# A change to a kernel

A Trainium2 kernel in raw Bass. Each change is traced through the code before it is run; then its result is given, and at the end why.

## The inputs

From the reference program:

~~~python
kernel_name = 'mk_decoder_preln_d1_seqx_r8_9d40ed'
~~~

The reference program's inputs, by name, type and shape:

~~~text
x: float32 [4, 512, 128]
ctx_1024: float32 [4, 77, 128]
L0_attn_w_norm_in: float32 [128]
L0_attn_conv_w: float32 [128, 4]
L0_attn_conv_b: float32 [128]
L0_attn_wq: float32 [128, 512]
L0_attn_wk: float32 [128, 512]
L0_attn_wv: float32 [128, 1024]
L0_attn_w_out: float32 [1024, 128]
L0_attn_w_spike: float32 [128, 512]
L0_attn_w_au: float32 [128, 64]
L0_attn_b_au: float32 [64]
L0_attn_w_ad: float32 [64, 512]
L0_attn_b_ad: float32 [512]
L0_attn_alpha_spike: float32 [1, 8, 64]
L0_attn_w_beta: float32 [128, 8]
L0_attn_b_beta: float32 [8]
L0_attn_beta_spike: float32 [1, 8, 64]
L0_attn_w_hn: float32 [8, 128]
L0_attn_w_u1: float32 [128, 64]
L0_attn_b_u1: float32 [64]
L0_attn_w_u2: float32 [64, 128]
L0_attn_b_u2: float32 [128]
L0_attn_w_ffn: float32 [128]
L0_attn_w_ff1: float32 [128, 512]
L0_attn_w_ff3: float32 [128, 512]
L0_attn_w_ff2: float32 [512, 128]
L0_xattn_Wq: float32 [128, 1024]
L0_xattn_bq: float32 [1024]
L0_xattn_Wk: float32 [128, 1024]
L0_xattn_bk: float32 [1024]
L0_xattn_Wv: float32 [128, 1024]
L0_xattn_bv: float32 [1024]
L0_xattn_Wo: float32 [1024, 128]
L0_xattn_bo: float32 [128]
L0_xattn_ln_gamma: float32 [128]
L0_xattn_ln_beta: float32 [128]
L0_ffn_k0: bool [256, 512]
L0_ffn_k1: bool [512, 512]
L0_ffn_k2: bool [512, 128]
L0_ffn_s0: float32 []
L0_ffn_s1: float32 []
L0_ffn_s2: float32 []
~~~

## The kernel

This version passes the check below. Parts that the changes do not touch are left out, as marked.

~~~python
from contextlib import ExitStack
import concourse.bass as bass
from concourse import mybir
P = 128
F32 = mybir.dt.float32
U32 = mybir.dt.uint32
U8 = mybir.dt.uint8
ACT = mybir.ActivationFunctionType
ALU = mybir.AluOpType
AX = mybir.AxisListType
VEC = {}
_at = 0
# ... lines 13 to 18 left out
NVEC = _at
def decoder_kernel(nc, x, ctx_in, vec_in, wq, wk, w_spike, wv, w_out, w_au, w_ad, w_beta, w_u1, w_u2,
                   w_ff1, w_ff3, w_ff2, Wq, Wk, Wv, Wo, k0, k1, k2, out):
    B, T, D = x.shape
    TOK = B * T
    NT = TOK // P
    DK, DV = 64, 128
    HP = wq.shape[1] // P
    C = 64
    NC = T // C
    LEVELS = 6
# ... lines 30 to 33 left out
    S = ctx_in.shape[1]
# ... lines 35 to 37 left out
    with ctx:
        def sb(name, shape, dt=F32):
            return ctx.enter_context(nc.sbuf_tensor(name, shape, dt))
        def sem(name):
            return ctx.enter_context(nc.semaphore(name))
        banks = ctx.enter_context(nc.psum_tensor("banks", [P, 8 * 512], F32))
        bank = [banks[:, 512 * i:512 * i + 512] for i in range(8)]
# ... lines 45 to 47 left out
        aT, bT = gates[:, 0], gates[:, 1]
        zT = sb("zT", [P, TOK])
        hT = sb("hT", [P, TOK])
        wv_sb = sb("wv_sb", [P, HP, 2, DV])
# ... lines 52 to 54 left out
        bdones = sb("bdones", [P, P])
# ... lines 56 to 76 left out
        wad_sb = region([HP, P])
        wbeta_rep = region([HP, 2, DK])
        bspike_bd = region([HP, P])
        auT_all = region([TOK])
# ... lines 81 to 83 left out
        NQK = 2 * HP
        GROUPS = 4
        ROWS = P // GROUPS
        NPAIR = T // P
# ... lines 88 to 108 left out
        half = sb("half", [P, NT])
# ... lines 110 to 147 left out
        bc_mm, qk_ok = sem("bc_mm"), sem("qk_ok")
        charged, fired = sem("charged"), sem("fired")
        NQ_ALL = NQK * NPAIR
# ... lines 151 to 158 left out
        def charge(ve, t):
# ... lines 160 to 162 left out
            ve.scalar_tensor_tensor(mem[:, :, t], neg_mem, -0.9, mem[:, :, t], ALU.mult, ALU.add).then_inc(charged, 1)
# ... lines 164 to 178 left out
        W = C // 2
        beta_ring = spare_region([2, HP, TOK // NC])
        EA = spare_region([3, LEVELS + 1, HP, C])
        spk = spare_region([2, B * C])
        zal = spare_region([B * C])
        used[0] = h0_at
        al0 = region([B * C])
        be0 = region([B * C])
        Z = region([LEVELS - 1, HP, C])
        X = region([HP, C])
        assert used[0] <= au_at
        used[0] = au_at
        KS = region([2, HP, C])
# ... lines 192 to 195 left out
        XT = region([2, HP, C])
        assert used[0] <= wqk_at
        used[0] = wqk_at
        KSn = region([2, HP, C])
        res = region([HP, DV])
        assert used[0] <= sq_at
        used[0] = sq_at
        KQ = region([4, 2, HP, C])
# ... lines 204 to 206 left out
        U = region([HP, DV])
        On = region([HP, DV])
        used[0] = prologue_end
        late_mask = region([LEVELS, W])
        eye = region([C])
        ms = mom[:, 0:4, 0:HP]
        def paired(k):
# ... lines 214 to 220 stand in the diff
        zeroed, cleared = sem("zeroed"), sem("cleared")
        folded = sem("folded")
        kq_ok = sem("kq_ok")
# ... lines 224 to 229 left out
        e_ok = sem("e_ok")
        x_init = sem("x_init")
        x0_mm, x0_ok = sem("x0_mm"), sem("x0_ok")
        z_mm, z_ok = sem("z_mm"), sem("z_ok")
        x_mm, x_ok = sem("x_mm"), sem("x_ok")
        xt_mm, xt_ok = sem("xt_mm"), sem("xt_ok")
        ksn_mm, ksn_ok = sem("ksn_mm"), sem("ksn_ok")
        res_mm, res_ok = sem("res_mm"), sem("res_ok")
        u_mm, u_ok = sem("u_mm"), sem("u_ok")
# ... lines 239 to 244 stand in the diff
        s_dec, s_mm, s_ok = sem("s_dec"), sem("s_mm"), sem("s_ok")
        yout_mm, yout_ok = sem("yout_mm"), sem("yout_ok")
        ROUNDS = NC * B
        NKQ = LEVELS + 1
        NKS = LEVELS
        NTOT = LEVELS - 1
        NINV = LEVELS - 1
        NX = NINV - 1
        NZERO = 6
        NFOLD = LEVELS + 1
        head_rows = [slice(C * par, C * par + C) for par in range(2)]
        def first_half(t, l):
            return t.rearrange("p a (j s t) -> p a j s t", s=2, t=1 << l)[:, :, :, 0, :]
# ... lines 258 to 272 stand in the diff
                self.it, self.b = it, it % B
                self.tok = slice(self.b * T + c * C, self.b * T + c * C + C)
                self.c = c
                self.two, self.three, self.four = it % 2, it % 3, it % 4
                self.chunk = slice(self.b * C, self.b * C + C)
        class Gate:
            def __init__(self, n):
                self.n, self.c, self.hp, self.two = n, n // HP, n % HP, n % 2
            def tokens(self, t):
                return t.rearrange("p (b t) -> p b t", b=B)[:, :, self.c * C:self.c * C + C]
        def by_chunk(t):
            return t.rearrange("p (b t) -> p b t", b=B)
        GATES = NC * HP
        QUARTER = C // HP
# ... lines 287 to 296 left out
        with nc.Block() as block:
            @block.sync
            def _(sp):
# ... lines 300 to 316 left out
            def _(gp):
# ... lines 318 to 321 left out
                gp.memset(half[:, :], -0.5).then_inc(consts, 1)
                gp.memset(h0T[:, :, 0:PAD], 0.0).then_inc(consts, 1)
                gp.memset(mean_w[:, :], 1.0 / D).then_inc(consts, 1)
                gp.memset(bdones[:, :], 1.0).then_inc(consts, 1)
# ... lines 326 to 339 left out
                def scales(first, n, done):
                    cols = slice(first * B, (first + n) * B)
                    gp.wait_ge(mean_ok, first + n)
                    gp.wait_ge(ss_ok, first + n)
# ... lines 344 to 346 left out
                    gp.tensor_tensor(inv_std[:, cols], spread_eps[:, cols], half[:, cols], ALU.pow).then_inc(st, 1)
                    gp.wait_ge(st, done + 2)
                    gp.tensor_tensor(total[:, cols], square_sum[:, cols], inv_std[:, cols], ALU.mult).then_inc(st, 1)
                    gp.wait_ge(st, done + 3)
                    gp.tensor_tensor(total[:, cols], total[:, cols], inv_std[:, cols], ALU.mult).then_inc(st, 1)
# ... lines 352 to 355 left out
                    gp.tensor_tensor(r2[:, cols], spread_eps[:, cols], half[:, cols], ALU.pow).then_inc(st, 1)
                    gp.wait_ge(st, done + 6)
                    gp.tensor_tensor(rr[:, cols], inv_std[:, cols], r2[:, cols], ALU.mult).then_inc(st, 1)
                    gp.wait_ge(st, done + 7)
                    gp.tensor_tensor(bh[:, cols], neg_mean[:, cols], rr[:, cols], ALU.mult).then_inc(std_ok, 1)
                    gp.tensor_tensor(bz[:, cols], neg_mean[:, cols], inv_std[:, cols], ALU.mult).then_inc(std_ok, 1)
# ... lines 362 to 365 left out
                gp.wait_ge(masks, 2 + 3 * LEVELS)
                gp.memset(wad_sb[R:P], 0.0).then_inc(padded, 1)
                gp.wait_ge(padded, 1)
                gp.memset(auT_all[R:P], 0.0).then_inc(padded, 1)
# ... lines 370 to 373 left out
                for par in range(2):
                    gp.tensor_copy(pick[:, ROWS + par:ROWS + par + 1], bdones[:, C * par:C * par + 1]).then_inc(pick_ok, 1)
# ... lines 376 to 378 left out
                gp.memset(EA, 0.0).then_inc(cleared, 1)
                gp.wait_ge(cleared, 1)
                gp.wait_ge(folded, NFOLD)
                for slot in range(3):
                    gp.tensor_copy(EA[:, slot, 0], eye.unsqueeze(1).broadcast_to([P, HP, C])).then_inc(zeroed, 1)
                gp.wait_ge(h_ok, NPAIR)
                gp.memset(Z, 0.0).then_inc(zeroed, 1)
# ... lines 386 to 389 left out
                def keys(n):
                    if n.it >= 2:
                        gp.wait_ge(ksn_mm, n.it - 1)
                    gp.wait_ge(beta_ok, (n.c + 1) * HP)
                    gp.wait_ge(qk_ok, NQK * (n.c // 2 + 1))
                    gp.tensor_tensor(KS[:, n.two], kT[:, :, n.tok], beta_ring[:, n.c % 2, :, n.chunk], ALU.mult)\
                        .then_inc(keys_ok, 1)
                def products(n):
# ... lines 398 to 401 left out
                    gp.wait_ge(alpha_ok, (n.c + 1) * HP)
                    a = aT[:, :, n.tok].rearrange("p a (j s) -> p a j s", s=2)
                    gp.tensor_tensor(tot_of[1], a[:, :, :, 0], a[:, :, :, 1], ALU.mult).then_inc(tot_ok, 1)
# ... lines 405 to 412 left out
                    gp.tensor_tensor(decay[:, n.b, :], tot_of[NTOT][:, :, 0], tot_of[NTOT][:, :, 1],
                                     ALU.mult).then_inc(dec_ok, 1)
                def root(n):
                    gp.wait_ge(o_sq, n.it + 1)
                    gp.tensor_tensor(ms[:, 0, :], ms[:, 0, :], ms[:, 3, :], ALU.add).then_inc(ms_ok, 1)
# ... lines 418 to 427 left out
            def _(ve):
                def row_sums(k):
                    ve.wait_ge(x_loaded[k], 16)
                    ve.tensor_reduce(of_pair(total, k), x_in(k), AX.X, ALU.add).then_inc(sum_done, 1)
                    ve.wait_ge(sum_done, k + 1)
                    ve.tensor_scalar(of_pair(neg_mean, k), of_pair(total, k), -1.0 / D, None, ALU.mult).then_inc(mean_ok, 1)
# ... lines 434 to 437 left out
                def keep_au(k):
                    ve.wait_ge(au_sg, k + 1)
                    ve.scalar_tensor_tensor(in_pair(auT, k), by_batch(bank[AU_BANK][0:R, :]), v("b_au", 0, R),
                                            by_batch(au_sig[:, k % 2]), ALU.add, ALU.mult).then_inc(au_ok, 1)
# ... lines 442 to 446 left out
                def invert(n):
# ... lines 448 to 450 left out
                    ve.tensor_scalar(nrm_e, nrm, 1e-6, None, ALU.add).then_inc(nrm_add, 1)
                    ve.wait_ge(nrm_add, n + 1)
                    ve.reciprocal(nrm_e, nrm_e).then_inc(nrm_inv, 1)
                def scale(k, j):
                    ve.wait_ge(bc_mm, 2 * k + j // GROUPS + 1)
                    ve.wait_ge(raw_ok, k * NQK + j + 1)
                    ve.tensor_tensor(qk_dst(j, k), qk_dst(j, k), by_batch(bank[spread_bank(k, j % GROUPS)]), ALU.mult)\
                        .then_inc(qk_ok, 1)
# ... lines 459 to 461 left out
                def scale_key(n):
                    ve.wait_ge(alpha_ok, (n.c + 1) * HP)
# ... lines 464 to 467 left out
                def scale_query(n):
                    ve.tensor_tensor(KQ[:, n.four, 1], qT[:, :, n.tok], aT[:, :, n.tok], ALU.mult).then_inc(kq_ok, 1)
                def prefix(n, l):
                    ve.wait_ge(lvl_mm, n.it * LEVELS + l + 1)
# ... lines 472 to 481 left out
                    ve.tensor_tensor(second, second, by, ALU.mult).then_inc(kq_ok, 1)
                def suffix(n, l):
                    first = first_half(KS[:, n.two], l)
                    ve.wait_ge(lvl_mm, n.it * LEVELS + l + 1)
# ... lines 486 to 492 left out
                    ve.tensor_tensor(first, first, by, ALU.mult).then_inc(ks_ok, 1)
                def diagonal(n):
# ... lines 495 to 497 left out
                    ve.tensor_tensor(EA[:, n.three, LEVELS], diag_out, eye.unsqueeze(1).broadcast_to([P, HP, C]), ALU.mult)\
                        .then_inc(aq_ok, 1)
                    ve.wait_ge(aq_ok, n.it + 1)
                def keep(n, l):
                    late = late_mask[:, l].rearrange("p (j t) -> p j t", t=1 << l).bitcast(U32).unsqueeze(1).unsqueeze(1)\
                        .broadcast_to([P, 2, HP, W >> l, 1 << l])
                    pair = EA[:, n.three].rearrange("p e a t -> p e (a t)")[:, l:LEVELS + 1:LEVELS - l]
                    kept = pair.rearrange("p x (a j s t) -> p x a j s t", a=HP, s=2, t=1 << l)[:, :, :, :, 1]
                    if l:
                        ve.wait_ge(e_ok, n.it * LEVELS + l)
                    ve.copy_predicated(kept, late, level_out(l).rearrange("p a x j t -> p x a j t")).then_inc(e_ok, 1)
# ... lines 509 to 515 stand in the diff
                    ve.tensor_tensor(at_, at_, packed(psXT, l), ALU.add).then_inc(xt_ok, 1)
                def update(n, half):
                    ve.wait_ge(s_dec, n.it + 1)
                    ve.wait_ge(s_mm, n.it + 1)
                    heads = slice(2 * half, 2 * half + 2)
                    ve.tensor_tensor(state[:, n.b, heads, :], state[:, n.b, heads, :], value_out[:, heads], ALU.add)\
                        .then_inc(s_ok, 1)
                def spikes(g):
                    ve.wait_ge(fired, (g.c + 1) * C + 1)
                    if g.n >= 2:
                        ve.wait_ge(beta_mm, g.n - 1)
                    ve.tensor_scalar(by_chunk(spk[:, g.two]), g.tokens(aT[:, g.hp]), 1.0, None, ALU.is_gt)\
                        .then_inc(spk_ok, 1)
                def drive(g):
                    ve.wait_ge(ab_mm, g.n + 1)
                    ve.wait_ge(spk_ok, g.n + 1)
                    if g.n:
                        ve.wait_ge(al0_ok, g.n)
                    ve.scalar_tensor_tensor(zal, spk[:, g.two], v("alpha_spike", g.hp), psG[:, 0:B * C],
# ... lines 535 to 548 stand in the diff
                        ve.tensor_scalar(wout_sb[:, h, :], wout_sb[:, h, :], v("w_hn", h), None, ALU.mult)\
                            .then_inc(wout_ok, 1)
                def spike(t, h):
# ... lines 552 to 555 left out
                def body(prev, cur, nxt, aft, aft2, gate, gate_old, scan, ramp):
                    for l in range(1, NINV + 1):
# ... lines 558 to 562 left out
                        spike(scan, h)
                        if nxt and l < NINV:
                            add_x(nxt, l)
# ... lines 566 to 571 stand in the diff
                        spike(scan, h + 3)
                        if aft:
                            suffix(aft, l)
                        spike(scan, h + 4)
                        if aft:
                            keep(aft, l)
                        spike(scan, h + 5)
                        if l == 1 and gate:
                            spikes(gate)
                        if l == 2 and gate_old:
# ... lines 582 to 597 stand in the diff
                    spike(scan, 6 * NINV + 1)
# ... lines 599 to 604 stand in the diff
                    row_sums(k)
                ve.memset(neg_mem, 0.0).then_inc(fired, 1)
                ve.wait_ge(vec_in_ok, 16)
# ... lines 608 to 611 left out
                for hp in range(HP):
                    ve.tensor_scalar(bspike_bd[:, hp, :], bdones[:, :], v("beta_spike", hp), None, ALU.mult)\
                        .then_inc(gate_w, 1)
                ve.wait_ge(masks, 2 + 3 * LEVELS)
                for l in range(LEVELS):
                    halves = mask[:, l, :].rearrange("p (x j s t) -> p x j s t", x=2, s=2, t=1 << l)[:, :, :, 1, :]
                    ve.tensor_tensor(late_mask[:, l].rearrange("p (j t) -> p j t", t=1 << l), halves[:, 0], halves[:, 1],
                                     ALU.add).then_inc(folded, 1)
                ve.wait_ge(eye_ok, 1)
                ve.tensor_tensor(eye, ident[:, 0:C], ident[:, C:2 * C], ALU.add).then_inc(folded, 1)
                ve.wait_ge(folded, NFOLD)
                first = [Gate(g) for g in range(HP)]
# ... lines 624 to 675 left out
            def _(pe):
# ... lines 677 to 683 left out
                def turn_z(k):
                    pe.wait_ge(zn_ok, k + 1)
                    pe.wait_ge(qk_ok, NQK)
# ... lines 687 to 702 left out
                def drive_in(n):
                    pe.wait_ge(h_ok, n // HP + 1)
                    if n >= HP:
                        pe.wait_ge(qk_ok, NQK)
# ... lines 707 to 727 left out
                def sum_squares(k, h):
# ... lines 729 to 735 left out
                    for g, rows in enumerate(group_rows):
                        last = pe.matmul(bank[SS_BANK][rows, :], pick[:, at:at + ROWS], sq_buf[:, GROUPS * h + g, :],
                                         start=k <= 1 and h == 0, stop=k in (0, NPAIR - 1) and h == 1, skip_group_check=True)
                    last.then_inc(ss_mm, 1)
                def spread_norm(k, h):
# ... lines 741 to 748 left out
                    pe.wait_ge(sq_ok, NQ_ALL if k else NQK)
                    if k or h:
                        pe.wait_ge(qk_ok, k * NQK + GROUPS * h)
                    at = DK * norm_row(k, h)
                    for g, rows in enumerate(group_rows):
# ... lines 754 to 760 stand in the diff
                        pe.wait_ge(folded, NFOLD)
                        pe.wait_ge(sd_ok, NSD)
                        pe.wait_ge(qk_ok, NQK)
                    pe.wait_ge(kq_ok, n.it * NKQ + l + 1)
                    if l == 0:
                        pe.wait_ge(keys_ok, n.it + 1)
                    else:
                        pe.wait_ge(ks_ok, n.it * NKS + l)
                    if n.it or l:
# ... lines 770 to 792 stand in the diff
                    if n.it >= 2:
                        pe.wait_ge(s_ok, (n.it - 1) * 2)
                        pe.wait_ge(s_mm, n.it - 1)
                    for head in crossed:
                        (rows, hp), (to, a) = from_head(*head), to_time(*head)
                        last = pe.matmul(ksn_out[to, a], KS[rows, n.two, hp], eye[rows], start=True, stop=True)
                    last.then_inc(ksn_mm, 1)
                def make_z(n, l):
                    pe.wait_ge(e_ok, n.it * LEVELS + l + 1)
                    if n.it == 0 and l == 1:
                        pe.wait_ge(qk_ok, NQ_ALL)
                    if l == 1:
# ... lines 805 to 832 stand in the diff
                    pe.wait_ge(ksn_ok, min(n.it + 2, ROUNDS))
# ... lines 834 to 855 stand in the diff
                    if swap:
                        pe.wait_ge(o_half, n.it + 1)
                    elif n.it:
                        pe.wait_ge(yout_ok, n.it * 2)
                    for s in range(2):
                        for par in range(2):
                            hp = 2 * ((par + swap) % 2) + s
                            (rows, hp), (to, a) = from_head(par, hp), to_time(par, hp)
# ... lines 864 to 869 stand in the diff
                        pe.wait_ge(au_ok, NPAIR)
# ... lines 871 to 878 stand in the diff
                    if g.n == 0:
                        pe.wait_ge(gate_w, 1 + HP)
                    pe.matmul(psG[:, 0:B * C], wbeta_rep[:, g.hp].rearrange("p a b -> p (a b)"), g.tokens(hT[:, :]),
                              start=True, stop=False, skip_group_check=True)
                    pe.matmul(psG[:, 0:B * C], bspike_bd[:, g.hp, :], spk[:, g.two],
                              start=False, stop=True, skip_group_check=True).then_inc(beta_mm, 1)
                def read_chunk(n):
# ... lines 886 to 902 stand in the diff
                    pe.wait_ge(on_ok, n.it + 1)
                    for a in range(HP):
                        last = pe.transpose(turned[:, a, :], On[:, a, :], ident[:, :])
                    last.then_inc(yout_mm, 1)
                def body(prev, cur, nxt, aft, aft2, gate, gate_old, scan, ramp):
                    for l in range(1, NINV + 1):
# ... lines 909 to 914 left out
                        if nxt:
                            make_z(nxt, l)
                        if l == 1 and gate_old:
                            beta_sums(gate_old)
                        if l == 2 and nxt:
                            turn_ks(nxt)
                        if cur:
# ... lines 922 to 925 left out
                            if l == 5:
                                read_state(cur, 0)
                                write_state(cur)
# ... lines 929 to 944 stand in the diff
                        read_chunk(cur)
                    if aft2:
                        level(aft2, 0)
                first = [Gate(g) for g in range(HP)]
                pe.wait_ge(eye_ok, 1)
                for _ in range(7):
# ... lines 951 to 968 left out
                project(6, 2)
                sum_squares(0, 0)
# ... lines 971 to 987 stand in the diff
                beta_sums(first[2])
# ... lines 989 to 994 stand in the diff
                project(21, 4)
                sum_squares(2, 1)
# ... lines 997 to 1006 left out
            def _(ac):
# ... lines 1008 to 1043 left out
                def keep_z(k):
                    ac.wait_ge(zn_mm, k + 1)
                    ac.copy(in_pair(zT[:, :], k), by_batch(bank[6 + k % 2])).then_inc(zT_ok, 1)
# ... lines 1047 to 1051 left out
                def keep_drive(n):
                    ac.wait_ge(sd_mm, n + 1)
                    ac.mul(in_pair(aT[:, n % HP], n // HP), by_batch(bank[drive_bank(n)]), 2.0).then_inc(sd_ok, 1)
# ... lines 1055 to 1059 left out
                def keep_qk(n, count=1):
                    for m in range(n, n + count):
# ... lines 1062 to 1065 left out
                        ac.copy(qk_dst(j, k), by_batch(bank[project_bank(m)])).then_inc(raw_ok, 1)
# ... lines 1067 to 1069 left out
                def norm_root(n):
                    ac.wait_ge(ss_mm, (2, 2 * NPAIR)[n])
                    if n:
                        ac.wait_ge(nrm_add, n)
# ... lines 1074 to 1080 stand in the diff
                        ac.wait_ge(cleared, 2)
# ... lines 1082 to 1088 stand in the diff
                def keep_ks(n):
                    ac.wait_ge(ksn_mm, n.it + 1)
                    ac.copy(KSn[:, n.two], ksn_out).then_inc(ksn_ok, 1)
# ... lines 1092 to 1098 left out
                def keep_res(n):
                    ac.wait_ge(res_mm, n.it + 1)
                    ac.copy(res, value_out).then_inc(res_ok, 1)
                def keep_u(n):
                    ac.wait_ge(u_mm, n.it + 1)
                    ac.copy(U, value_out).then_inc(u_ok, 1)
# ... lines 1105 to 1119 left out
                def soft_alpha(g):
                    ac.wait_ge(zal_ok, g.n + 1)
                    if g.n:
                        ac.wait_ge(alpha_ok, g.n)
                    ac.activation(al0, zal, ACT.Sigmoid, bias=v("b_ad", g.hp)).then_inc(al0_ok, 1)
                def soft_beta(g):
                    ac.wait_ge(beta_mm, g.n + 1)
                    if g.n:
                        ac.wait_ge(beta_ok, g.n)
                    ac.activation(be0, psG[:, 0:B * C], ACT.Sigmoid, bias=v("b_beta", g.hp)).then_inc(be0_ok, 1)
# ... lines 1130 to 1168 left out
                first = [Gate(g) for g in range(HP)]
# ... lines 1170 to 1255 left out
        sq, cen, gate, y1, n0, x1, n1 = [region([T]) for _ in range(7)]
# ... lines 1257 to 1296 left out
        with nc.Block() as block:
            @block.sync
            def _(sp):
# ... lines 1300 to 1323 left out
            def _(gp):
                gp.memset(KB, 0.0).then_inc(kb_zero, 1)
                gp.wait_ge(tw, TW_SIGN)
                gp.tensor_scalar(w0_sb, k0_sb, 2.0, -1.0, ALU.mult, ALU.add).then_inc(signs, 1)
                gp.tensor_scalar(w1_sb, k1_sb, 2.0, -1.0, ALU.mult, ALU.add).then_inc(signs, 1)
                gp.tensor_scalar(w2_sb, k2_sb, 2.0, -1.0, ALU.mult, ALU.add).then_inc(signs, 1)
                gp.wait_ge(signs, 3)
                gp.tensor_tensor(w0_sb[:, 0], w0_sb[:, 0], w0_sb[:, 1], ALU.subtract).then_inc(signs, 1)
                gp.tensor_scalar(s0x2, v("s0"), 2.0, None, ALU.mult).then_inc(signs, 1)
                gp.tensor_scalar(s1x2, v("s1"), 2.0, None, ALU.mult).then_inc(signs, 1)
                gp.tensor_tensor(centre_w, ident[:, :], mean_w[:, :], ALU.subtract).then_inc(signs, 1)
                def root(b, k):
                    gp.wait_ge(n_eps, b * NORMS + k + 1)
                    gp.tensor_tensor(stat[:, 1], stat[:, 0], half[:, 0:NTB], ALU.pow).then_inc(n_rs, 1)
# ... lines 1338 to 1350 left out
            def _(pe):
# ... lines 1352 to 1408 left out
                def feed_forward(b):
# ... lines 1410 to 1420 left out
                    for f in range(FT):
                        pe.wait_ge(ff_ok, b * FT + f + 1)
                        pe.matmul(bank[0][:, :], wff2_sb[:, f, :], FH[:, f, :], start=f == 0, stop=False,
                                  skip_group_check=True)
# ... lines 1425 to 1470 left out
                def weigh(b, n):
# ... lines 1472 to 1478 left out
                    for h in range(XH):
                        a, par = h // 2, h % 2
# ... lines 1481 to 1607 left out
            def _(ac):
# ... lines 1609 to 1612 left out
                def keep_centred(b, k):
# ... lines 1614 to 1620 left out
                    ac.copy(cen, bank[2][:, :]).then_inc(cen_out, 1)
# ... lines 1622 to 1624 left out
                def front_gate(b):
# ... lines 1626 to 1628 left out
                    ac.activation(gate, bank[5][:, :], ACT.Sigmoid, bias=v("b_u2")).then_inc(gate_ok, 1)
# ... lines 1630 to 1653 left out
                def keep_values(b):
                    ac.wait_ge(vb_mm, b + 1)
                    for j in range(2):
                        ac.copy(VB[:, j * 512:(j + 1) * 512], (bank[2], bank[7])[j][0:S, :]).then_inc(vb_ok, 1)
# ... lines 1658 to 1675 left out
                def keep_row(b):
# ... lines 1677 to 1679 left out
                    ac.copy(y_t, bank[3][:, :]).then_inc(row_out, 1)
                ac.wait_ge(kb_zero, 1)
                for b in range(B + 1):
# ... lines 1683 to 1685 left out
                    if b == 0:
                        ac.wait_ge(ctx_mm, 1)
                        ac.copy(ctxT, bank[0][:, 0:B * S].rearrange("p (b s) -> p b s", b=B)).then_inc(ctx_ok, 1)
# ... lines 1689 to 1702 left out
                    if now:
                        if b:
                            ac.wait_ge(vb_mm, b)
                        ac.copy(cb, ctxT[:, b]).then_inc(cb_ok, 1)
# ... lines 1707 to 1737 left out
            def _(ve):
                def factors(b, k):
                    ve.wait_ge(n_mm, b * NORMS + k + 1)
                    ve.tensor_scalar(stat[:, 0], bank[3][:, 0:NTB], EPS[k], None, ALU.add).then_inc(n_eps, 1)
# ... lines 1742 to 1744 left out
                def front_act(b):
                    ve.wait_ge(u1_sig, b + 1)
                    ve.scalar_tensor_tensor(u1_act, bank[5][0:R, :], v("b_u1", 0, R), u1_gate,
                                            ALU.add, ALU.mult).then_inc(u1_ok, 1)
                def front_y1(b):
                    ve.wait_ge(gate_ok, b + 1)
                    ve.wait_ge(at_mm, b + 1)
                    ve.tensor_tensor(gate, gate, bank[4][:, :], ALU.mult).then_inc(gated, 1)
                    ve.wait_ge(gated, b + 1)
                    ve.tensor_tensor(y1, gate, zT[:, row(b)], ALU.add).then_inc(y1_ok, 1)
                def add_attention(b):
                    ve.wait_ge(wo_mm, b + 1)
                    ve.scalar_tensor_tensor(ao, bank[0][:, :], v("bo"), n1, ALU.add, ALU.add).then_inc(wo_ok, 1)
                def after_attention(b):
# ... lines 1759 to 1764 left out
                    ve.scalar_tensor_tensor(x2, n2, v("ln_beta"), x1, ALU.add, ALU.add).then_inc(x2_ok, 1)
                    factors(b, 3)
                    ve.tensor_tensor(n3, cen, bank[3][:, :], ALU.mult).then_inc(n_out, 1)
                def feed_forward(b):
                    factors(b, 0)
                    ve.scalar_tensor_tensor(n0, y1, v("w_ffn"), bank[3][:, :], ALU.mult, ALU.mult).then_inc(n_out, 1)
# ... lines 1771 to 1780 left out
                def less_max(b, n):
# ... lines 1782 to 1784 left out
                    for j, (a0, na) in enumerate(NP3):
                        heads = slice(2 * a0, 2 * (a0 + na))
                        ps = bank[4 + j][:, 0:2 * na * S].rearrange("p (h s) -> p h s", s=S)
# ... lines 1788 to 1842 left out
def pack_vectors(a, np):
    rows = {
        "conv_w": a["L0_attn_conv_w"], "conv_b": a["L0_attn_conv_b"][:, None],
        "w_norm": a["L0_attn_w_norm_in"][:, None], "b_ad": a["L0_attn_b_ad"].reshape(-1, P).T,
        "alpha_spike": a["L0_attn_alpha_spike"].reshape(-1, P).T,
        "beta_spike": a["L0_attn_beta_spike"].reshape(-1, P).T,
        "b_au": a["L0_attn_b_au"][:, None], "b_u1": a["L0_attn_b_u1"][:, None],
# ... lines 1850 to 1858 left out
    packed = np.zeros((P, NVEC), np.float32)
# ... lines 1860 to 1883 left out
~~~

## The check

Each version is built for the chip and then run in the instruction-level simulator with its race detector on. The run must end, and the outputs must be finite and agree with the reference within bounds. A version can fail by a data race, a semaphore race, a deadlock, NaN or inf, wrong values, a read of memory that it has not written, or a refusal by the build. The simulator fills memory that was never written with NaN and refuses most reads of bytes that still belong to an earlier tile.

## Change 1, to the kernel above

~~~diff
--- before.py
+++ after.py
@@ -214,7 +214,9 @@
             return banks[:, k * 512:(k + 2) * 512].rearrange("p (a n) -> p a n", a=HP)
         psL, psR = paired(0), paired(2)
         psG = bank[5]
-        psZX, psXT = bank[6], bank[7]
+        psZX = paired(6)
+        psZX_half = psZX[:, :, 0:W]
+        psXT = psG[:, B * C:B * C + HP * W].rearrange("p (a n) -> p a n", a=HP)
         diag_out, level_at = psL[:, :, 0:C], psL[:, :, C:2 * C]
         value_out, ksn_out = psR[:, :, 0:DV], psR[:, :, DV:DV + C]
         o_out = turned = bank[4].rearrange("p (a n) -> p a n", a=HP)
@@ -239,6 +241,7 @@
         o_half, o_old = sem("o_half"), sem("o_old")
         spk_ok = sem("spk_ok")
         ab_mm, zal_ok, al0_ok, alpha_ok = sem("ab_mm"), sem("zal_ok"), sem("al0_ok"), sem("alpha_ok")
+        count_mm = sem("count_mm")
         beta_mm, be0_ok, beta_ok = sem("beta_mm"), sem("be0_ok"), sem("beta_ok")
         o_mm, o_sq = sem("o_mm"), sem("o_sq")
         ms_ok, rr_ok, on_ok = sem("ms_ok"), sem("rr_ok"), sem("on_ok")
@@ -258,15 +261,38 @@
         def second_half(t, l):
             return t.rearrange("p a (j s t) -> p a j s t", s=2, t=1 << l)[:, :, :, 1, :]
         def packed(ps, l):
-            return ps[:, 0:HP * W].rearrange("p (a j t) -> p a j t", a=HP, t=1 << l)
+            return ps.rearrange("p a (j t) -> p a j t", t=1 << l)
         def level_out(l):
             return level_at.rearrange("p a (x j t) -> p a x j t", x=2, t=1 << l)
-        x0_out = psZX[:, 0:HP * C].rearrange("p (a t) -> p a t", a=HP)
+        x0_out = psZX[:, :, 0:C]
+        def counts(g):
+            if g.n <= HP:
+                return psG[:, B * C:2 * B * C]
+            return psL[:, 0:2, 2 * C:4 * C]
+        def counts_as(g, t):
+            return t if g.n <= HP else t.rearrange("p (a n) -> p a n", a=2)
+        def counts_by_chunk(g):
+            if g.n <= HP:
+                return by_chunk(counts(g))
+            return counts(g).rearrange("p a (x t) -> p a x t", x=2)
+        def by_chunk_as(g, t):
+            return t if g.n <= HP else t.rearrange("p (a x) t -> p a x t", x=2)
+        straight = [(par, 2 * t + s) for par in range(2) for t in range(2) for s in range(2)]
         crossed = [(par, 2 * ((par + swap) % 2) + s) for s in range(2) for swap in range(2) for par in range(2)]
         def from_head(par, hp):
             return head_rows[par], hp
         def to_time(par, hp):
             return head_rows[hp // 2], 2 * par + hp % 2
+        def at_level(par, hp):
+            return head_rows[hp // 2], 2 * par + (hp // 2 + hp) % 2
+        def at_x(par, hp):
+            return head_rows[hp // 2], 2 * (hp % 2) + par
+        def at_z(par, hp):
+            return head_rows[hp % 2], 2 * (hp // 2) + par
+        def at_xt(par, hp):
+            return head_rows[hp % 2], 2 * ((hp // 2 + hp) % 2) + par
+        def at_res(par, hp):
+            return head_rows[hp % 2], 2 * par + hp // 2
         class Round:
             def __init__(self, it):
                 c = it // B
@@ -509,7 +535,7 @@
                 def add_x(n, l):
                     ve.wait_ge(x_mm, n.it * NX + l)
                     at_ = first_half(X, l)
-                    ve.tensor_tensor(at_, at_, packed(psZX, l), ALU.add).then_inc(x_ok, 1)
+                    ve.tensor_tensor(at_, at_, packed(psZX_half, l), ALU.add).then_inc(x_ok, 1)
                 def add_xt(n, l):
                     ve.wait_ge(xt_mm, n.it * NINV + l)
                     at_ = second_half(XT[:, n.two], l)
@@ -535,14 +561,15 @@
                                             ALU.mult, ALU.add).then_inc(zal_ok, 1)
                 def alpha(g):
                     ve.wait_ge(al0_ok, g.n + 1)
-                    ve.scalar_tensor_tensor(g.tokens(aT[:, g.hp]), by_chunk(psG[:, B * C:2 * B * C]), 0.0, by_chunk(al0),
-                                            ALU.is_equal, ALU.max).then_inc(alpha_ok, 1)
+                    ve.wait_ge(count_mm, g.n + 1)
+                    ve.scalar_tensor_tensor(by_chunk_as(g, g.tokens(aT[:, g.hp])), counts_by_chunk(g), 0.0,
+                                            by_chunk_as(g, by_chunk(al0)), ALU.is_equal, ALU.max).then_inc(alpha_ok, 1)
                 def beta(g):
                     ve.wait_ge(be0_ok, g.n + 1)
                     if g.c >= 2:
                         ve.wait_ge(keys_ok, (g.c - 1) * B)
-                    ve.scalar_tensor_tensor(beta_ring[:, g.c % 2, g.hp], psG[:, B * C:2 * B * C], 0.0, be0,
-                                            ALU.is_gt, ALU.mult).then_inc(beta_ok, 1)
+                    ve.scalar_tensor_tensor(counts_as(g, beta_ring[:, g.c % 2, g.hp]), counts(g), 0.0,
+                                            counts_as(g, be0), ALU.is_gt, ALU.mult).then_inc(beta_ok, 1)
                 def scale_out():
                     ve.wait_ge(wout_ld, 16)
                     for h in range(2 * HP):
@@ -566,6 +593,8 @@
                         spike(scan, h + 1)
                         if nxt:
                             add_xt(nxt, l)
+                        if l == 4 and gate:
+                            drive(gate)
                         spike(scan, h + 2)
                         if aft:
                             prefix(aft, l)
@@ -582,16 +611,12 @@
                             beta(gate_old)
                         if l == 3 and aft2:
                             scale_key(aft2)
-                        if l == 4 and gate:
-                            drive(gate)
                         if l == 4 and aft2:
                             scale_query(aft2)
                     spike(scan, 6 * NINV)
                     if cur:
                         update(cur, 0)
                         update(cur, 1)
-                    if gate:
-                        alpha(gate)
                     if aft2:
                         prefix(aft2, 0)
                         suffix(aft2, 0)
@@ -599,6 +624,8 @@
                     if aft2:
                         diagonal(aft2)
                         keep(aft2, 0)
+                    if gate:
+                        alpha(gate)
                     if cur and cur.it == ROUNDS - 2:
                         scale_out()
                 for k in range(NPAIR):
@@ -754,7 +781,11 @@
                         last = pe.matmul(bank[spread_bank(k, g)][:, :], spread[rows, at:at + 2 * DK],
                                          nrm_e[rows, :], start=True, stop=True)
                     last.then_inc(bc_mm, 1)
-                def level(n, l):
+                def level(n, l, gate=None, gate_old=None):
+                    if l == 1 and gate_old:
+                        pe.wait_ge(alpha_ok, gate_old.n + 1)
+                    if l == 3 and gate_old:
+                        pe.wait_ge(beta_ok, gate_old.n + 1)
                     if n.it == 0 and l == 0:
                         pe.wait_ge(zeroed, NZERO)
                         pe.wait_ge(cleared, 2)
@@ -770,23 +801,24 @@
                         pe.wait_ge(e_ok, n.it * LEVELS + l)
                     if l == 0:
                         for head in crossed:
-                            (rows, hp), (to, a) = from_head(*head), to_time(*head)
+                            (rows, hp), (to, a) = from_head(*head), at_level(*head)
                             pe.matmul(diag_out[to, a], KS[rows, n.two, hp], qT[rows, hp, n.tok],
                                       start=True, stop=True)
                     late = KQ[:, n.four].rearrange("p x a (j s t) -> p a x j s t", s=2, t=1 << l)[:, :, :, :, 1, :]
                     for head in crossed:
-                        (rows, hp), (to, a) = from_head(*head), to_time(*head)
+                        (rows, hp), (to, a) = from_head(*head), at_level(*head)
                         last = pe.matmul(level_out(l)[to, a], KS[rows, n.two, hp], late[rows, hp],
                                          start=True, stop=True)
                     last.then_inc(lvl_mm, 1)
                 def turn_start(n):
                     if n.it == 0:
                         pe.wait_ge(sd_ok, NSD)
+                        pe.wait_ge(qk_ok, NQ_ALL)
                     pe.wait_ge(x_init, n.it + 1)
                     pe.wait_ge(x_ok, n.it * NX)
-                    for hp in range(HP):
-                        for rows in head_rows:
-                            last = pe.matmul(x0_out[rows, hp], XT[rows, n.two, hp], eye[rows], start=True, stop=True)
+                    for head in crossed:
+                        (rows, a), (to, q) = at_xt(*head), at_x(*head)
+                        last = pe.matmul(x0_out[to, q], XT[rows, n.two, a], eye[rows], start=True, stop=True)
                     last.then_inc(x0_mm, 1)
                 def turn_ks(n):
                     pe.wait_ge(ks_ok, (n.it + 1) * NKS)
@@ -805,28 +837,32 @@
                         pe.wait_ge(x0_ok, n.it + 1)
                     else:
                         pe.wait_ge(x_ok, n.it * NX + l - 1)
-                    for hp in range(HP):
-                        for rows in head_rows:
-                            last = pe.matmul(packed(psZX, l)[rows, hp], EA[rows, n.three, l, hp], first_half(X, l)[rows, hp],
-                                             start=True, stop=True)
+                    for head in crossed:
+                        (rows, a), (_, q), (to, z) = at_level(*head), at_x(*head), at_z(*head)
+                        last = pe.matmul(packed(psZX_half, l)[to, z], EA[rows, n.three, l, a], first_half(X, l)[rows, q],
+                                         start=True, stop=True)
                     last.then_inc(z_mm, 1)
                 def make_x(n, l):
                     pe.wait_ge(z_ok, n.it * NINV + l)
                     if l >= 2:
                         pe.wait_ge(xt_ok, n.it * NINV + l - 1)
-                    for hp in range(HP):
-                        for rows in head_rows:
-                            last = pe.matmul(packed(psZX, l)[rows, hp], XT[rows, n.two, hp],
-                                             first_half(Z[:, l - 1], l)[rows, hp], start=True, stop=True)
+                    for head in crossed:
+                        (rows, a), (_, z), (to, q) = at_xt(*head), at_z(*head), at_x(*head)
+                        last = pe.matmul(packed(psZX_half, l)[to, q], XT[rows, n.two, a],
+                                         first_half(Z[:, l - 1], l)[rows, z], start=True, stop=True)
                     last.then_inc(x_mm, 1)
-                def make_xt(n, l):
+                def make_xt(n, l, gate, gate_old):
+                    if l == 1 and gate_old:
+                        pe.wait_ge(be0_ok, gate_old.n + 1)
+                    if l == 5 and gate:
+                        pe.wait_ge(zal_ok, gate.n + 1)
                     pe.wait_ge(z_ok, n.it * NINV + l)
                     if n.it or l >= 2:
                         pe.wait_ge(xt_ok, n.it * NINV + l - 1)
-                    for hp in range(HP):
-                        for rows in head_rows:
-                            last = pe.matmul(packed(psXT, l)[rows, hp], Z[rows, l - 1, hp],
-                                             second_half(XT[:, n.two], l)[rows, hp], start=True, stop=True)
+                    for head in straight:
+                        (rows, a), (_, z) = at_xt(*head), at_z(*head)
+                        last = pe.matmul(packed(psXT, l)[rows, a], Z[rows, l - 1, z],
+                                         second_half(XT[:, n.two], l)[rows, a], start=True, stop=True)
                     last.then_inc(xt_mm, 1)
                 def values(n):
                     pe.wait_ge(s_ok, n.it * 2)
@@ -834,22 +870,22 @@
                     for par in range(2):
                         for half, to in enumerate(head_rows):
                             pe.matmul(value_out[to, 2 * par:2 * par + 2], hT[:, n.tok],
-                                      wv_sb[:, 2 * half:2 * half + 2, par, :], start=True, stop=False,
+                                      wv_sb[:, half:HP:2, par, :], start=True, stop=False,
                                       skip_group_check=True)
                 def correct(n):
                     pe.wait_ge(kq_ok, (n.it + 1) * NKQ)
                     for head in crossed:
-                        (rows, hp), (to, a) = from_head(*head), to_time(*head)
+                        (rows, hp), (to, a) = from_head(*head), at_res(*head)
                         last = pe.matmul(value_out[to, a], KQ[rows, n.four, 0, hp],
                                          state[rows, n.b, hp, :], start=False, stop=True, skip_group_check=True)
                     last.then_inc(res_mm, 1)
                 def solve(n):
                     pe.wait_ge(res_ok, n.it + 1)
                     pe.wait_ge(xt_ok, (n.it + 1) * NINV)
-                    for hp in range(HP):
-                        for rows in head_rows:
-                            last = pe.matmul(value_out[rows, hp], XT[rows, n.two, hp], res[rows, hp, :],
-                                             start=True, stop=True)
+                    for head in crossed:
+                        (rows, a), (_, r), (to, q) = at_xt(*head), at_res(*head), at_x(*head)
+                        last = pe.matmul(value_out[to, q], XT[rows, n.two, a], res[rows, r, :],
+                                         start=True, stop=True)
                     last.then_inc(u_mm, 1)
                 def read_state(n, swap):
                     pe.wait_ge(kq_ok, (n.it + 1) * NKQ)
@@ -864,6 +900,13 @@
                             last = pe.matmul(o_out[to, a], KQ[rows, n.four, 1, hp], state[rows, n.b, hp, :],
                                              start=s == 0 and not swap, stop=False, skip_group_check=True)
                     last.then_inc(o_old if swap else o_half, 1)
+                def spike_counts(g, aft=None):
+                    if aft:
+                        pe.wait_ge(e_ok, aft.it * LEVELS + 4)
+                    if g.n:
+                        pe.wait_ge(beta_ok, g.n)
+                    pe.wait_ge(spk_ok, g.n + 1)
+                    pe.matmul(counts(g), bdones[:, :], counts_as(g, spk[:, g.two]), start=True, stop=True).then_inc(count_mm, 1)
                 def spike_sums(g):
                     pe.wait_ge(spk_ok, g.n + 1)
                     if g.n == 0:
@@ -871,8 +914,7 @@
                         pe.wait_ge(padded, 2)
                     if g.n:
                         pe.wait_ge(beta_ok, g.n)
-                    pe.matmul(psG[:, 0:B * C], wad_sb[:, g.hp, :], g.tokens(auT_all), start=True, stop=True)
-                    pe.matmul(psG[:, B * C:2 * B * C], bdones[:, :], spk[:, g.two], start=True, stop=True)\
+                    pe.matmul(psG[:, 0:B * C], wad_sb[:, g.hp, :], g.tokens(auT_all), start=True, stop=True)\
                         .then_inc(ab_mm, 1)
                 def beta_sums(g):
                     pe.wait_ge(alpha_ok, g.n + 1)
@@ -886,17 +928,17 @@
                     pe.wait_ge(e_ok, (n.it + 1) * LEVELS)
                     pe.wait_ge(o_old, n.it + 1)
                     pe.wait_ge(u_ok, n.it + 1)
-                    for hp in range(HP):
-                        for rows in head_rows:
-                            last = pe.matmul(o_out[rows, hp], EA[rows, n.three, LEVELS, hp], U[rows, hp, :],
-                                             start=False, stop=True, skip_group_check=True)
+                    for head in straight:
+                        (rows, o), (_, a), (_, q) = to_time(*head), at_level(*head), at_x(*head)
+                        last = pe.matmul(o_out[rows, o], EA[rows, n.three, LEVELS, a], U[rows, q, :],
+                                         start=False, stop=True, skip_group_check=True)
                     last.then_inc(o_mm, 1)
                 def write_state(n):
                     pe.wait_ge(ksn_ok, n.it + 1)
                     pe.wait_ge(u_ok, n.it + 1)
                     for head in crossed:
-                        (to, hp), (rows, a) = from_head(*head), to_time(*head)
-                        last = pe.matmul(value_out[to, hp], KSn[rows, n.two, a], U[rows, a, :],
+                        (to, hp), (rows, a), (_, q) = from_head(*head), to_time(*head), at_x(*head)
+                        last = pe.matmul(value_out[to, hp], KSn[rows, n.two, a], U[rows, q, :],
                                          start=True, stop=True)
                     last.then_inc(s_mm, 1)
                 def turn_out(n):
@@ -929,16 +971,20 @@
                                 read_state(cur, 1)
                         if nxt and l < NINV:
                             make_x(nxt, l)
+                        if l == 4 and gate and gate.n <= HP:
+                            spike_counts(gate)
+                        if l == 4 and gate:
+                            spike_sums(gate)
                         if nxt:
-                            make_xt(nxt, l)
+                            make_xt(nxt, l, gate, gate_old)
+                        if l == 4 and gate and gate.n > HP:
+                            spike_counts(gate, aft)
                         if aft:
-                            level(aft, l)
+                            level(aft, l, gate, gate_old)
                         if l == 3 and cur:
                             correct(cur)
                         if l == 3 and prev:
                             turn_out(prev)
-                        if l == 3 and gate:
-                            spike_sums(gate)
                     if aft:
                         turn_start(aft)
                     if cur:
@@ -971,17 +1017,20 @@
                 gate_in(3)
                 sum_squares(0, 1)
                 project(8, 2)
+                spike_counts(first[0])
                 spike_sums(first[0])
                 project(10, 1)
                 spread_norm(0, 0)
                 beta_sums(first[0])
                 project(11, 2)
+                spike_counts(first[1])
                 spike_sums(first[1])
                 spread_norm(0, 1)
                 project(13, 1)
                 beta_sums(first[1])
                 sum_squares(1, 0)
                 project(14, 2)
+                spike_counts(first[2])
                 spike_sums(first[2])
                 turn_z(0)
                 turn_z(1)
@@ -989,6 +1038,7 @@
                 sum_squares(1, 1)
                 turn_z(2)
                 turn_z(3)
+                spike_counts(first[3])
                 spike_sums(first[3])
                 project(16, 5)
                 sum_squares(2, 0)
@@ -1074,7 +1124,7 @@
                     ac.activation(nrm, bank[SS_BANK][:, :], ACT.Sqrt).then_inc(nrm_ok, 1)
                 def copy_z(n, l):
                     ac.wait_ge(z_mm, n.it * NINV + l)
-                    ac.copy(first_half(Z[:, l - 1], l), packed(psZX, l)).then_inc(z_ok, 1)
+                    ac.copy(first_half(Z[:, l - 1], l), packed(psZX_half, l)).then_inc(z_ok, 1)
                 def start_xt(n):
                     if n.it == 0:
                         ac.wait_ge(zeroed, NZERO)
@@ -1082,7 +1132,11 @@
                     ac.wait_ge(e_ok, n.it * LEVELS + 1)
                     if n.it >= 2:
                         ac.wait_ge(u_mm, n.it - 1)
-                    ac.copy(XT[:, n.two], EA[:, n.three, 0]).then_inc(x_init, 1)
+                    a = EA[:, n.three, 0].rearrange("p (r s) t -> p s r t", s=2)
+                    ac.copy(XT[:, n.two, 0:2], a[:, 0])
+                    for rows, other in (head_rows, head_rows[::-1]):
+                        last = ac.copy(XT[other, n.two, 2:4], a[rows, 1])
+                    last.then_inc(x_init, 1)
                 def copy_start(n):
                     ac.wait_ge(x0_mm, n.it + 1)
                     ac.copy(X, x0_out).then_inc(x0_ok, 1)
~~~

### Trace

1. The hunks in order.
- PSUM views: `psZX` becomes banks 6 and 7, and `psXT` moves to bank 5 columns 256 to 383.
- A new semaphore `count_mm`.
- Slot maps `at_level`, `at_x`, `at_z`, `at_xt`, `at_res`, plus `counts(g)`, which is bank 5 for `g.n <= HP` and bank 0 otherwise.
- VectorE: `add_x`, `alpha` and `beta` views change; `drive` moves earlier in l=4; `alpha` moves after `keep(aft2, 0)`.
- TensorE: new waits in `level`, `turn_start` and `make_xt`; new slots in `make_z`, `make_x`, `solve`, `values`, `correct`, `read_chunk` and `write_state`.
- TensorE also gets `spike_counts`, split out of `spike_sums`, and both now run at l=4 or in the prologue.
- ScalarE: `copy_z` takes the new view, and `start_xt` becomes three copies.

2. Shapes. `counts_as` splits B*C into a=2 to match `psL[:, 0:2, 2*C:4*C]`, which is [P, 2, 128], so B is 4. The splits "(a x) t" and "a (x t)" with x=2 then fit. Bank 5 holds 512 columns: drive or beta sums at 0 to 255, early counts at 256 to 511, `psXT` at 256 to 383. Slots 0 and 1 of `psL` are both in bank 0, so late counts fill columns 128 to 255 and 384 to 511, beside diag and level data at 0 to 127 of each slot. One matmul, one bank: legal.

3. Does `start_xt` send each head to its `at_xt` place? `at_level` gives rows hp//2 and slot 2*par+s, with s=(hp//2+hp)%2. For hp=0 and 3, s=0 and hp%2 equals hp//2, so the rows stay; `XT[:, n.two, 0:2] = a[:, 0]` puts them in slot par. For hp=1 and 2, s=1 and the rows swap; `(head_rows, head_rows[::-1])` copies 0:64 to 64:128 and back, into slots 2+par. This matches `at_xt` for all eight heads.

4. Only the last of those copies increments `x_init`. Are the first two ordered for `turn_start`? The Trainium skill gives ScalarE a strict FIFO queue and fires an engine-attached increment on completion. The last copy is behind the others on that queue. `x_init` still rises by one per round, agreeing with `pe.wait_ge(x_init, n.it + 1)`. The three destinations are disjoint.

5. Contraction rows of each matmul.
- `turn_start`: XT rows hp%2 against `eye[rows]`.
- `make_z`: EA rows hp//2, X rows hp//2.
- `make_x` and `make_xt`: XT and Z both on hp%2.
- `solve`: XT and res on hp%2.
- `read_chunk`: EA and U on hp//2, output on hp//2 as `read_state` laid it out.
- `write_state`: KSn and U on hp//2.
- `values` fills rows half with `wv_sb[:, half:HP:2]`, heads half and half+2, in slots 2*par+hp//2, which is `at_res`.
All agree, so no value error comes from the renaming.

6. Row tiles sharing a bank. The skill warns that two row tiles of one tiling mode into one bank and quadrant collide if nothing orders them. `turn_start` and `make_x` read row tile hp%2 and write bank 6+hp%2; `make_z` reads hp//2 and writes bank 6+hp//2; `level` and `correct` read par and write bank par of their pair; `solve` reads hp%2 and writes bank 2+hp%2. `make_xt` is in one bank, but row tile r writes only partitions of half r. Successive uses of banks 6 and 7 are parted by x0_ok, z_ok and x_ok.

7. Bank 5 in a steady trip. `beta_sums(gate_old)` at l=1 waits alpha_ok, and `alpha` follows `add_xt(nxt, 5)` on VectorE, so that read is over. `make_xt` at l=1 waits be0_ok, so ScalarE has read the beta sum. At l=4, can `spike_sums` hit `add_xt(3)` still reading? Its own beta_ok dates from VectorE l=2 and is too early. The preceding `make_x(4)`, however, has `pe.wait_ge(xt_ok, n.it * NINV + l - 1)`, which is add_xt 3. `make_xt(5)` waits zal_ok, so `drive` has finished.

8. Counts in bank 0. `spike_counts(gate, aft)` waits e_ok at it*6+4, which is keep(aft, 3), so VectorE has left the bank. `level` 4 and 5 write other columns; start clears bits, not data. `alpha` follows `keep(aft2, 0)`, itself behind the last level matmul; the next level at l=1 waits alpha_ok. `beta` runs after VectorE has passed level 2, and level 3 waits beta_ok. `spk` is not overwritten early: spikes(g) waits beta_mm of g-2, later on TensorE than its counts.

9. Can early counts in bank 5 be overwritten by `make_xt`? Gates 0 to 2 are in the prologue, and so is gate 3 but for its beta, which runs in the first trip. Gate 4 would be lost if `nxt` existed during its trip or the following one. The pipeline names prev, cur, nxt, aft, aft2 suggest `nxt` starts two trips after aft2, while gate 4 belongs to the first trip; the loop that builds the trips is left out.

10. Deadlock. `drive` needs `spike_sums`, which TensorE issues before `make_xt(4)`; `add_xt(4)`, ahead of `drive`, needs that `make_xt` anyway. `alpha` is now behind `prefix(aft2, 0)`, which needs `level(aft2, 0)`. That needs earlier gates: chunk c needs alpha up to 4c+3, finished a trip earlier if trip i carries gate 4+i. Does be0_ok at `make_xt(1)` block? ScalarE must reach `soft_beta` without needing z level 2; its body is left out. The new NQ_ALL wait in `turn_start` is earlier than the one in `make_z`; whether the scales precede it on VectorE is in left-out lines.

11. Prologue. `spike_counts(first[0])` precedes the gate_w wait. It reads `bdones`, and spk_ok comes from VectorE after VectorE used `bdones` for `bspike_bd`. Later `spike_counts` calls wait beta_ok, so the previous gate's counts have been read.

12. Weighing. No printed line shows a fault. The riskiest new access is `spike_sums` into bank 5 next to `add_xt(3)`, closed by make_x's wait on xt_ok. What remains open is the unseen order on ScalarE and in the ramp, where a deadlock would be the likeliest failure. The forecast is that the check is passed.

Verdict before the run: it passes the check (chance of passing: 71 in 100).

### Result

The version passed the check.

## Why change 1 passed

A near version failed with a data race:

~~~text
PsumBankConflict: PSUM bank conflict (core 0): DVE READ(banks) and the earlier PE WRITE(banks) both use PSUM bank 0, partitions 0-31, and nothing orders them: the earlier instruction is PE instruction #241 and engine DVE is only synchronized with PE instructions through #240.
Prior Instruction I-6645 :  PE Matmult wait:S[spk_ok]>=6 out=[dt.float32@banks_set+128:[[4096, 128], [256, 2], [1, 128]]] in=[dt.float32@gates_set+15872:[[16384, 128], [1, 256]], dt.float32@bdones_set:[[128, 128], [1, 128]]] start_tensor_calc=True stop_tensor_calc=True tile_size=(128, 128) tile_position=(0, 0)  update:S[count_mm]++1
[cut]
~~~

From that version to this one:

~~~diff
--- before.py
+++ after.py
@@ -901,5 +901,7 @@
                                              start=s == 0 and not swap, stop=False, skip_group_check=True)
                     last.then_inc(o_old if swap else o_half, 1)
-                def spike_counts(g):
+                def spike_counts(g, aft=None):
+                    if aft:
+                        pe.wait_ge(e_ok, aft.it * LEVELS + 4)
                     if g.n:
                         pe.wait_ge(beta_ok, g.n)
@@ -976,8 +978,8 @@
                         if nxt:
                             make_xt(nxt, l, gate, gate_old)
+                        if l == 4 and gate and gate.n > HP:
+                            spike_counts(gate, aft)
                         if aft:
                             level(aft, l, gate, gate_old)
-                        if l == 4 and gate and gate.n > HP:
-                            spike_counts(gate)
                         if l == 3 and cur:
                             correct(cur)
~~~

The easiest place to break was bank 0. For `g.n > HP`, `counts(g)` is `psL[:, 0:2, 2 * C:4 * C]`, beside the level columns that VectorE reads there. The deciding rule, from the Trainium skill, is that PSUM must be guarded by bank and quadrant: disjoint columns still collide.

In the near version the counts matmul followed `level(aft, l, gate, gate_old)` at l == 4. The level's `last.then_inc(lvl_mm, 1)` freed VectorE to read level 4 while the counts matmul was still unordered. The message shows this: `wait:S[spk_ok]>=6` makes it gate 5, the first gate past HP = 4, its output starts at column 128, and VectorE knows PE only through #240 while the counts matmul is #241. The reading instruction is not named; likely it is `keep(aft, 4)`.

Here both sides are closed. Before the write, `pe.wait_ge(e_ok, aft.it * LEVELS + 4)` covers keeps 0 to 3, so VectorE has finished level 3. After it, `level` 4 is issued, and `prefix` waits `lvl_mm` for that level before `keep(aft, 4)` runs. The skill states that matmuls complete in program order, so that increment covers the counts too. Once counts comes first it no longer stands behind level 4's own `e_ok` wait, hence the added one.

The trace in hindsight. The forecast was right. Step 8 decided it: it found the `e_ok` wait at it*6+4 and tied it to keep(aft, 3), which is correct. It argued the other side only by "write other columns", and did not say that level 4's `lvl_mm` increment, issued after the counts, is what holds back the next VectorE read. That ordering is what the near version lacked.

Step 12 put the risk in bank 5, whereas the near version failed in bank 0.

Steps 9 and 10 rested on a guessed trip schedule, and step 11 on an unprinted VectorE order. The result settles their doubts about lost counts and deadlock in the simulator; the chip was not run.

To carry over. When a matmul is added into a PSUM bank and quadrant that another engine also reads, check both sides by bank and quadrant: the earlier reads must be waited for, and the next read must be ordered behind an increment carried by the new matmul, by a later matmul or by a drain after it, even if the columns are disjoint.
